# A change to a kernel

A Trainium2 kernel in raw Bass. Each change is traced through the code before it is run; then its result is given, and at the end why.

## The inputs

From the reference program:

~~~python
kernel_name = 'mk_sandwich_d2_jaxref_r8_b6bcf8'
~~~

The reference program's inputs, by name, type and shape:

~~~text
L0_attn_x: float32 [32, 256, 128]
L0_attn_W_q: float32 [64, 128]
L0_attn_W_k: float32 [64, 128]
L0_attn_W_v: float32 [1024, 128]
L0_attn_W_nudge: float32 [16, 4, 4]
L0_attn_chamber_bonus: float32 [16, 16]
L0_attn_W_out: float32 [128, 1024]
L0_attn_simple_roots: float32 [4, 4]
L0_ffn_w1_w: float32 [512, 128]
L0_ffn_w1_s: float32 [512]
L0_ffn_w2_w: float32 [512, 128]
L0_ffn_w2_s: float32 [512]
L0_ffn_h1_w: float32 [512, 512]
L0_ffn_h1_s: float32 [512]
L0_ffn_h2_w: float32 [512, 512]
L0_ffn_h2_s: float32 [512]
L0_ffn_w3_w: float32 [128, 512]
L0_ffn_w3_s: float32 [128]
L1_attn_Wi: float32 [128, 128]
L1_attn_bi: float32 [128]
L1_attn_Wh: float32 [128, 128]
L1_attn_bh: float32 [128]
L1_ffn_gate_w: float32 [128, 32]
L1_ffn_shared_gate_w: float32 [128, 256]
L1_ffn_shared_up_w: float32 [128, 256]
L1_ffn_shared_down_w: float32 [256, 128]
L1_ffn_routed_gate_w: float32 [32, 128, 256]
L1_ffn_routed_up_w: float32 [32, 128, 256]
L1_ffn_routed_down_w: float32 [32, 256, 128]
~~~

## The kernel

This version passes the check below. Parts that the changes do not touch are left out, as marked.

~~~python
from contextlib import ExitStack
import concourse.bass as bass
from concourse import mybir
F32 = mybir.dt.float32
F32R = mybir.dt.float32r
BF16 = mybir.dt.bfloat16
I32 = mybir.dt.int32
ALU = mybir.AluOpType
ACT = mybir.ActivationFunctionType
AX = mybir.AxisListType
P = 128
B, T, D = 32, 256, 128
HEADS, DH, DV = 16, 4, 64
TT = T // P
GH = 4
GROUPS = HEADS // GH
AUG = 32
# ... lines 18 to 24 stand in the diff
BANKS = 2
def wait(eng, sem, value):
    if isinstance(value, int) and value <= 0:
        return
    eng.wait_ge(sem, value)
def wait_apart(eng, sem, value, done):
    if not isinstance(value, int):
        value = eng.snap(eng.to_reg(value))
        eng.wait_ge(done, 1)
    wait(eng, sem, value)
# ... lines 35 to 40 left out
def attention_layer(nc, x, w_qk, w_v, w_rot, w_out, bonus0, bonus_step, x1_d):
    with ExitStack() as ctx:
        def sb(name, shape, dt=F32):
            return ctx.enter_context(nc.sbuf_tensor(name, shape, dt))
# ... lines 45 to 48 left out
        ident = sb("ident", [P, P])
        ident_b = sb("ident_b", [P, P], BF16)
        wqk = sb("wqk", [P, 2 * HEADS * DH])
        wv = sb("wv", [P, HEADS * DV])
        wrot = sb("wrot", [P, P])
        wout = sb("wout", [P, HEADS * DV // P, D])
# ... lines 55 to 63 stand in the diff
        mv_a = sb("mv_a", [P, TT, 2])
        ve_a = sb("ve_a", [P, TT])
        rstd_a = sb("rstd_a", [P, TT])
        xn = sb("xn", [P, TT, D])
        xnT = [sb(f"xnT{i}", [P, T]) for i in range(2)]
        sq1 = sb("sq1", [P, TT * 2 * HEADS, DH])
# ... lines 70 to 88 left out
        q5 = sb("q5", [P, TT, HEADS, DH + 1])
        k5 = sb("k5", [P, TT, HEADS, DH + 1])
        rest = [sb(f"rest{i}", [P, TT * HEADS * (DH + 1)]) for i in range(4)]
        q_part = sb("q_part", [P, 3, TT * HEADS, DH + 1], BF16)
        k_part = sb("k_part", [P, 3, TT * HEADS, DH + 1], BF16)
        q_aug = sb("q_aug", [P, TT * HEADS, AUG], BF16)
        k_aug = sb("k_aug", [P, TT * HEADS, AUG], BF16)
        q_augT = [sb(f"q_augT{i}", [P, GROUPS, T], BF16) for i in range(2)]
        k_augT = [sb(f"k_augT{i}", [P, GROUPS, T], BF16) for i in range(2)]
# ... lines 98 to 107 stand in the diff
        y_sb = sb("y_sb", [P, TT * D])
        xr = sb("xr", [P, TT, D])
        stat_y = sb("stat_y", [P, TT, 6])
# ... lines 111 to 115 left out
        score = [ps(f"score{j}", [P, 512]) for j in range(BANKS)]
        outp = ps("outp", [P, 2, T])
        total = ps("total", [P, 512])
        spread = ps("spread", [P, 2, T])
        front = ps("front", [P, 512])
        turned = ps("turned", [P, 512])
        turned_b = turned[:, :].bitcast(BF16)
        back = ps("back", [P, 512])
# ... lines 124 to 137 stand in the diff
            def row(b):
                return [v if 0 <= v < B else None for v in (b, b + 1, b + 2, b + 3, b - 1, b - 2)] + [b % 2]
            for b in range(-3, 3):
                step(*row(b))
            with eng.Fori(0, (B - 6) // 2) as i:
                for k in range(2):
                    b = 2 * i + (3 + k)
                    step(b, b + 1, b + 2, b + 3, b - 1, b - 2, 1 - k)
            for b in range(B - 3, B + 2):
# ... lines 147 to 162 stand in the diff
                                 else x[bass.ds(y, 1)].rearrange("o (i p) d -> p (o i) d", p=P)).then_inc(s["xr"], 16)
                    wait(sp, s["x1"], y + 1)
                    sp.dma_start(x1_d[:, y, :].rearrange("(i p) d -> p i d", p=P) if isinstance(y, int)
# ... lines 166 to 168 left out
            sp.wait_ge(s["x1_out"], 16 * B)
        @block.gpsimd
        def _(pool):
            def const(ins):
                const.n += 1
                ins.then_inc(s["const"], 1)
                pool.wait_ge(s["const"], const.n)
            const.n = 0
# ... lines 177 to 206 stand in the diff
                c = 0
                for k in range(3):
                    pool.tensor_scalar(parts[k], v, 1.0, 0.0, ALU.mult, ALU.add).then_inc(s[name], 1)
                    c += 1
                    if k < 2:
                        wait_apart(pool, s[name], STEPS_K * n + c, s["const"])
                        pool.tensor_tensor(rest[k + (2 if name == "qsplit" else 0)][:], v, parts[k],
                                           ALU.subtract).then_inc(s[name], 1)
                        c += 1
                        wait_apart(pool, s[name], STEPS_K * n + c, s["const"])
                        v = rest[k + (2 if name == "qsplit" else 0)][:]
            def rstd(mv, ve, out, name, n):
                wait_apart(pool, s["mv_" + name], TT * (n + 1), s["const"])
# ... lines 220 to 226 stand in the diff
                    did.c += 1
                    ins.then_inc(s["bon"], 1)
                    wait_apart(pool, s["bon"], BON * n + did.c, s["const"])
                did.c = 0
                def sig(r, w):
                    return sg[:, :, :, r:r + 1].to_broadcast([P, TT, HEADS, w])
                step_b = bond[:].rearrange("p (o h) c -> p o h c", o=1).to_broadcast([P, TT, HEADS, 8])
# ... lines 234 to 239 stand in the diff
                    t = bt[r][:].rearrange("p i h c -> p (i h) c")
                    sr = sg[:].rearrange("p i h r -> p (i h) r")[:, :, r:r + 1].to_broadcast([P, TT * HEADS, w])
                    did(pool.tensor_tensor(t, pair[:, :, :, 1], pair[:, :, :, 0], ALU.subtract))
                    did(pool.tensor_tensor(t, t, sr, ALU.mult))
# ... lines 244 to 258 stand in the diff
                    pool.tensor_scalar(rows[:, :, 0:3, :], kp[:, :, :, 0:DH], 1.0, 0.0, ALU.mult, ALU.add)
                    pool.tensor_scalar(rows[:, :, 3:5, :], kp[:, :, 0:2, 0:DH], 1.0, 0.0, ALU.mult, ALU.add)
# ... lines 261 to 274 stand in the diff
                    for lo, hi, k in ((0, 3, 0), (3, 5, 1), (5, 6, 2)):
                        pool.tensor_scalar(rows[:, :, lo:hi, :],
                                           qp[:, :, k:k + 1, 0:DH].to_broadcast([P, TT * HEADS, hi - lo, DH]),
# ... lines 278 to 330 stand in the diff
            def spread_out(z, g):
# ... lines 332 to 346 stand in the diff
                    return
                for c in pieces:
                    if c == 0:
                        wait(pe, s["y"], z)
                        wait(pe, s["val"], 4 * min(z + 3, B) if isinstance(z, int) else 4 * (z + 3))
                    wait(pe, s["onT"], GROUPS * z + c // 2 + 1)
                    for i in range(TT):
                        m = pe.matmul(back[:, i * P:(i + 1) * P], onT[1 - par][:, c, i * P:(i + 1) * P],
                                      wout[:, c, :], start=(c == 0 and i == 0), stop=(c == PAIRS_A - 1),
                                      skip_group_check=True)
                if c == PAIRS_A - 1:
                    m.then_inc(s["p_y"], 1)
            def values(f, par, k):
                if f is None:
                    return
                if k == 0:
                    wait(pe, s["y"], f - 2)
                wait(pe, s["val"], 4 * f + k)
                wait(pe, s["xnT_low"], f + 1)
                for n, (x_part, w_part) in enumerate(((0, 0), (0, 1), (1, 0))):
# ... lines 367 to 472 stand in the diff
            def copy_values(f, par, k):
# ... lines 474 to 512 stand in the diff
                    wait(act, s["q4"], n)
                    fr = front[:, T:2 * T].rearrange("p (i k h c) -> p i k h c", i=TT, k=2, c=DH)
# ... lines 515 to 522 stand in the diff
                    act.activation(y_sb[:], back[:, 0:TT * D], ACT.Copy).then_inc(s["y"], 1)
                if f is not None:
                    wait(act, s["p_qaT"], f + 1)
                    wait(act, s["p_score"], HEADS * (f - 1))
                    act.activation(q_augT[1 - par][:].rearrange("p g t -> p (g t)"), turned_b[:, :],
                                   ACT.Copy).then_inc(s["qaT"], 1)
            rounds(act, step)
        @block.vector
        def _(dve):
# ... lines 532 to 538 left out
            def rsqrt(ssg, r, nt, nu, name, n, half):
# ... lines 540 to 544 left out
                did(dve.tensor_scalar(r[0][:].bitcast(I32), ssg[:].bitcast(I32), -0.5, float(MAGIC),
                                      ALU.mult, ALU.add))
                for k in range(3):
                    w = half if k == 2 else 0.5
                    did(dve.tensor_tensor(nt[:], ssg[:], r[k][:], ALU.mult))
                    did(dve.scalar_tensor_tensor(out=nu[:], in0=nt[:], scalar=-w, in1=r[k][:], op0=ALU.mult,
# ... lines 551 to 557 stand in the diff
                wait(dve, s["p_sum"], GROUPS * (z + 1))
# ... lines 559 to 568 stand in the diff
                wait(dve, s["p_bc"], GROUPS * z + g + 1)
                wait(dve, s["raw"], GROUPS * z + g + 1)
                o = onT[1 - par][:, 2 * g:2 * g + 2, :]
                dve.tensor_tensor(o, spread[:], o, ALU.mult).then_inc(s["onT"], 1)
            def step(b, f, n, m, z, y, par):
                if f is not None:
                    wait(dve, s["ek"], f + 1)
                    wait(dve, s["bon"], BON * f)
                    dve.tensor_scalar(ek1[:], ek[:], 1.0, None, ALU.add).then_inc(s["ek1"], 1)
                    wait(dve, s["sq2"], f + 1)
                    dve.tensor_reduce(ss2[:], sq2[:], AX.X, ALU.add).then_inc(s["ss2"], 1)
# ... lines 580 to 585 left out
                if f is not None:
# ... lines 587 to 589 left out
                    dve.tensor_tensor(q5[:, :, :, 0:DH], qraw[:],
                                      r2[3][:].rearrange("p i (h o) -> p i h o", o=1)
                                      .to_broadcast([P, TT, HEADS, DH]), ALU.mult).then_inc(s["q4"], 1)
                if n is not None:
                    wait(dve, s["sq1"], n + 1)
                    dve.tensor_reduce(ss1[:], sq1[:], AX.X, ALU.add).then_inc(s["ss1"], 1)
                    dve.wait_ge(s["ss1"], n + 1)
# ... lines 597 to 602 stand in the diff
                    dve.tensor_tensor(qkn[:].rearrange("p i h c -> p (i h) c"),
                                      front[:, T:2 * T].rearrange("p (r c) -> p r c", c=DH),
                                      r1[3][:].rearrange("p (r o) -> p r o", o=1)
                                      .to_broadcast([P, TT * 2 * HEADS, DH]), ALU.mult).then_inc(s["qkn"], 1)
                if n is not None:
                    wait(dve, s["xnT_high"], n + 1)
                    wait(dve, s["p_v"], 4 * (n - 1))
                    dve.tensor_tensor(xnT_part[par][1][:], xnT[par][:], xnT_part[par][0][:].bitcast(F32),
                                      ALU.subtract).then_inc(s["xnT_low"], 1)
# ... lines 612 to 627 stand in the diff
                if m is not None:
                    wait(dve, s["xa"], 16 * (m + 1))
                    stats(xa[:].rearrange("p i d -> p (i d)"), stat_a, mv_a, "a", m)
                normalise(z, par, 3)
                if y is not None:
                    wait(dve, s["rstd_y"], y + 1)
                    for i in range(TT):
                        mm = dve.tensor_scalar(yn[:, i, :], y_sb[:, i * D:(i + 1) * D], mv_y[:, i, 0:1],
                                               rstd_y[:, i:i + 1], ALU.subtract, ALU.mult)
                    mm.then_inc(s["yn"], 1)
# ... lines 638 to 640 left out
                    dve.tensor_tensor(x1[:], yn[:], xr[:], ALU.add).then_inc(s["x1"], 1)
                if m is not None:
                    wait(dve, s["rstd_a"], m + 1)
                    wait(dve, s["p_xnT"], m)
                    for i in range(TT):
                        mm = dve.tensor_scalar(xn[:, i, :], xa[:, i, :], mv_a[:, i, 0:1], rstd_a[:, i:i + 1],
                                               ALU.subtract, ALU.mult)
                    mm.then_inc(s["xn"], 1)
                if f is not None:
                    wait(dve, s["p_kaT"], f + 1)
                    wait(dve, s["p_score"], HEADS * (f - 1))
                    dve.tensor_copy(k_augT[1 - par][:].rearrange("p g t -> p (g t)"), turned_b[:, :])\
                       .then_inc(s["kaT"], 1)
            rounds(dve, step)
CHUNK = 512
CT = CHUNK // P
# ... lines 657 to 664 left out
def mixing_layers(nc, x1_d, x3_d, w1, w2, h1, h2, w3, scales, w3_scale, wi, wh, rnn_bias, gate, sorted_d, keep):
    with ExitStack() as ctx:
        def sb(name, shape, dt=F32):
            return ctx.enter_context(nc.sbuf_tensor(name, shape, dt))
# ... lines 669 to 672 left out
        ident = sb("ident2", [P, P])
        before = sb("before", [P, P], BF16)
        ones = sb("ones", [P, P], BF16)
        pow_half = sb("pow_half2", [P, CT])
        rev = sb("rev", [P, E])
        w3_sb = sb("w3_sb", [P, HC, D])
        w1_part = [sb(f"w1_{n}", [P, HID], F32R) for n in ("high", "low")]
        w2_part = [sb(f"w2_{n}", [P, HID], F32R) for n in ("high", "low")]
        h1_part = [sb(f"h1_{n}", [P, HC, HID], F32R) for n in ("high", "low")]
        h2_part = [sb(f"h2_{n}", [P, HC, HID], F32R) for n in ("high", "low")]
# ... lines 683 to 693 left out
        xn2T_part = [sb(f"xn2T_{n}", [P, CHUNK], F32R) for n in ("high", "low")]
        th = [sb(f"th{i}", [P, CHUNK]) for i in range(2)]
        hT = [sb(f"hT{i}", [P, HC, CHUNK]) for i in range(3)]
        hT_part = [[sb(f"hT{i}_{n}", [P, HC, CHUNK], F32R) for n in ("high", "low")] for i in range(2)]
# ... lines 698 to 737 left out
        N_CONST = 11
        ctx.callback(clear, nc, list(s.values()))
        block = ctx.enter_context(nc.Block())
        def rounds(eng, step):
            def row(k, par):
# ... lines 743 to 756 left out
        def _(sp):
            for dst, src in ((w1_sb[:], w1), (w2_sb[:], w2), (wi_sb[:], wi), (wh_sb[:], wh), (gate_sb[:], gate),
# ... lines 759 to 762 left out
                sp.dma_start(dst, src).then_inc(s["w"], 16)
# ... lines 764 to 781 left out
        def _(pool):
            def const(ins):
                const.n += 1
                ins.then_inc(s["const"], 1)
                pool.wait_ge(s["const"], const.n)
            const.n = 0
            const(pool.memset(ident[:], 0.0))
            const(pool.affine_select(out=ident[:], in_=ident[:], compare_op=ALU.not_equal, fill=1.0, base=0,
                                     pattern=[[-1, P]], channel_multiplier=1))
            const(pool.memset(ones[:], 1.0))
            const(pool.affine_select(out=before[:], in_=ones[:], compare_op=ALU.is_gt, fill=0.0, base=0,
                                     pattern=[[1, P]], channel_multiplier=-1))
# ... lines 794 to 802 left out
            def low_part(c, m):
                if c is not None:
# ... lines 805 to 807 left out
                    pool.tensor_tensor(hT_part[1][1][:, m, :], hT[1][:, m, :],
                                       hT_part[1][0][:, m, :].bitcast(F32), ALU.subtract).then_inc(s["h2_low"], 1)
            def rstd(n, c):
                wait_apart(pool, s["mv" + n], CT * (c + 1), s["const"])
                pool.tensor_scalar(ve[n][:], mv[n][:, :, 1], 1.0, EPS, ALU.mult, ALU.add).then_inc(s["ve" + n], 1)
                wait_apart(pool, s["ve" + n], c + 1, s["const"])
                pool.tensor_tensor(rs[n][:], ve[n][:], pow_half[:], ALU.pow).then_inc(s["rs" + n], 1)
# ... lines 815 to 829 left out
            pool.wait_ge(s["p_y"], NC)
            pool.memset(hT[2][:], 0.0).then_inc(s["zeros"], 1)
        @block.tensor
        def _(pe):
# ... lines 834 to 837 left out
            def rnn_step(r, t):
# ... lines 839 to 841 left out
                pe.matmul(xi[:, o:o + B], wh_sb[:], state[:, prev:prev + B], start=False, stop=(t == STEPS - 1),
                          skip_group_check=True).then_inc(s["p_step"], 1)
            pe.wait_ge(s["w"], 176)
            pe.wait_ge(s["const"], N_CONST)
            pe.wait_ge(s["split"], 20)
            def step(p, a, c, v, r, h, q, par):
                if q is not None:
                    wait(pe, s["xn4"], q + 1)
                    wait(pe, s["hs"], min(q + 2, NC) if isinstance(q, int) else q + 2)
# ... lines 851 to 874 left out
                def recurrence_input():
                    if r is not None:
                        wait(pe, s["xn3T"], r + 1)
                        wait(pe, s["step"], STEPS * r)
                        pe.matmul(xi[:, :], wi_sb[:], xn3T[:], start=True, stop=False,
                                  skip_group_check=True).then_inc(s["p_xi"], 1)
# ... lines 881 to 893 left out
                def layer(w, src, first, m):
# ... lines 895 to 907 left out
                    for k in range(HC):
                        if m == 0:
                            wait(pe, s["h1_low" if first else "h2_low"], HC * c + k + 1)
                        mm = pe.matmul(main[m % 2][:, :], w[0][:, k, m * P:(m + 1) * P], src[1][:, k, :],
                                       start=False, stop=(k == HC - 1))
                    mm.then_inc(s["p_h1" if first else "p_h2"], 1)
# ... lines 914 to 945 left out
                def output(k):
                    if c is not None:
                        for m in range(HC):
                            mm = pe.matmul(yp[:, k * P:(k + 1) * P], hT[2][:, m, k * P:(k + 1) * P],
                                           w3_sb[:, m, :], start=(m == 0), stop=(m == HC - 1))
                        if k == CT - 1:
                            mm.then_inc(s["p_y"], 1)
# ... lines 953 to 972 left out
        def _(act):
            act.wait_ge(s["const"], N_CONST)
            def step(p, a, c, v, r, h, q, par):
# ... lines 976 to 1018 left out
                for m in range(HC):
# ... lines 1020 to 1024 left out
                    if c is not None:
                        rnn(2)
                        wait(act, s["p_h2"], HC * c + m + 1)
                        if m == 0:
                            wait(act, s["p_y"], c)
# ... lines 1030 to 1181 left out
def experts_layer(nc, x3_d, sorted_d, routed_d, gate_up, down, sh_gate_up, sh_down, out, keep):
    with ExitStack() as ctx:
        def sb(name, shape, dt=F32):
            return ctx.enter_context(nc.sbuf_tensor(name, shape, dt))
# ... lines 1186 to 1191 left out
        ident = sb("ident3", [P, P])
# ... lines 1193 to 1229 left out
        bank = [ps(f"bank{i}", [P, 512]) for i in range(8)]
# ... lines 1231 to 1237 left out
        N_CONST = 5
# ... lines 1239 to 1305 left out
            def const(ins):
                const.n += 1
                ins.then_inc(s["const"], 1)
                pool.wait_ge(s["const"], const.n)
# ... lines 1310 to 1518 left out
        def sb(name, shape, dt=F32):
            return ctx.enter_context(nc.sbuf_tensor(name, shape, dt))
# ... lines 1521 to 1527 left out
    w_rot = np.zeros((P, P), np.float32)
# ... lines 1529 to 1531 left out
        w_rot[q, q] = i["L0_attn_W_nudge"][h]
        w_rot[k, k] = i["L0_attn_simple_roots"].T
    bonus = i["L0_attn_chamber_bonus"].reshape(1, HEADS, 8, 2)
# ... lines 1535 to 1572 left out
~~~

## The check

Each version is built for the chip and then run in the instruction-level simulator with its race detector on. The run must end, and the outputs must be finite and agree with the reference within bounds. A version can fail by a data race, a semaphore race, a deadlock, NaN or inf, wrong values, a read of memory that it has not written, or a refusal by the build. The simulator fills memory that was never written with NaN and refuses most reads of bytes that still belong to an earlier tile.

## Change 1, to the kernel above

~~~diff
--- before.py
+++ after.py
@@ -18,7 +18,6 @@
 SC = 384
 EPS = 1e-5
 NORM_MIN2 = 1e-24
-MASKED = -1e38
 MAGIC = 0x5f3759df
 RING = 8
 PAIRS_A = HEADS // 2
@@ -55,9 +54,10 @@
         bon0 = sb("bon0", [P, HEADS, 8])
         bond = sb("bond", [P, HEADS, 8])
         pick = sb("pick", [P, GROUPS, AUG])
-        back_to = sb("back_to", [P, PAIRS_A, 2, DV])
-        mask_b = sb("mask_b", [P, P], BF16)
-        mask_f = sb("mask_f", [P, P])
+        high_row = sb("high_row", [P, HEADS])
+        back_row = sb("back_row", [P, HEADS])
+        low_row = sb("low_row", [P, HEADS])
+        low_sel = sb("low_sel", [P, 1])
         pow_half = sb("pow_half", [P, TT])
         xa = sb("xa", [P, TT, D])
         stat_a = sb("stat_a", [P, TT, 6])
@@ -98,10 +98,11 @@
         bonT = sb("bonT", [HEADS, T])
         cmax = sb("cmax", [HEADS, T])
         val = [sb(f"val{i}", [P, TT, HEADS, DV]) for i in range(2)]
-        prob = sb("prob", [P, RING, SC])
+        prob = sb("prob", [P, RING // 2, 3, 2, P])
         onT = [sb(f"onT{i}", [P, PAIRS_A, T]) for i in range(2)]
         rec = sb("rec", [P, T])
-        rec_part = [sb(f"rec_{i}", [P, T], F32R) for i in ("high", "low")]
+        rec_high = sb("rec_high", [P, T], F32R)
+        rec_both = sb("rec_both", [P, T], F32R)
         back_to_r = sb("back_to_r", [P, PAIRS_A, 2, DV], F32R)
         wv_part = [sb(f"wv_{i}", [P, HEADS * DV], F32R) for i in ("high", "low")]
         xnT_part = [[sb(f"xnT{k}_{i}", [P, T], F32R) for i in ("high", "low")] for k in range(2)]
@@ -124,14 +125,15 @@
         names = ("w", "const", "xa", "stat_a", "mv_a", "ve_a", "rstd_a", "xn", "p_xnT", "xnT", "p_qk", "sq1", "ss1",
                  "ssg1", "rsq1", "qkn", "p_qkT", "qkT", "p_rot", "sq2", "ek", "qraw", "ss2", "ssg2", "rsq2", "ek1",
                  "sg", "q4", "kcopy", "bon", "p_bonT", "bonT", "cmax", "p_cmax", "q5", "ksplit", "qsplit", "kaug",
-                 "qaug", "p_kaT", "p_qaT", "kaT", "qaT", "p_v", "val", "p_score", "prob", "p_out", "raw", "p_sum", "rec",
-                 "rec_high", "rec_low", "xnT_high", "xnT_low", "p_bc", "onT", "p_y",
+                 "qaug", "p_kaT", "p_qaT", "kaT", "qaT", "p_v", "val", "p_score", "prob", "masked", "p_out", "raw",
+                 "p_sum", "rec", "rec_high", "rec_both", "wv_split", "low_sel", "back_row", "back_r", "xnT_high", "xnT_low", "p_bc", "onT", "p_y",
                  "y", "stat_y", "mv_y", "ve_y", "rstd_y", "yn", "xr", "x1", "x1_out")
         s = {name: sem("a_" + name) for name in names}
         STEPS_K = 5
         BON = 11
         RSQ = 10
-        N_CONST = 30
+        N_IDENT = 4
+        N_CONST = 17
         ctx.callback(clear, nc, list(s.values()))
         block = ctx.enter_context(nc.Block())
         def rounds(eng, step):
@@ -147,16 +149,19 @@
                 step(*row(b))
         @block.sync
         def _(sp):
-            for dst, src in ((wqk[:], w_qk), (wv[:], w_v), (wrot[:], w_rot),
-                             (wout[:], w_out.rearrange("(c p) d -> p c d", p=P)),
-                             (bon0[:], bonus0.to_broadcast([P, HEADS, 8])),
-                             (bond[:], bonus_step.to_broadcast([P, HEADS, 8]))):
-                sp.dma_start(dst, src).then_inc(s["w"], 16)
+            def weights():
+                for dst, src in ((wqk[:], w_qk), (wrot[:], w_rot), (wv[:], w_v),
+                                 (bon0[:], bonus0.to_broadcast([P, HEADS, 8])),
+                                 (bond[:], bonus_step.to_broadcast([P, HEADS, 8])),
+                                 (wout[:], w_out.rearrange("(c p) d -> p c d", p=P))):
+                    sp.dma_start(dst, src).then_inc(s["w"], 16)
             def step(b, f, n, m, z, y, par):
                 if m is not None:
                     wait(sp, s["xn"], m)
                     sp.dma_start(xa[:], x[m].rearrange("(i p) d -> p i d", p=P) if isinstance(m, int)
                                  else x[bass.ds(m, 1)].rearrange("o (i p) d -> p (o i) d", p=P)).then_inc(s["xa"], 16)
+                if isinstance(m, int) and m == 0:
+                    weights()
                 if y is not None:
                     wait(sp, s["x1"], y)
                     sp.dma_start(xr[:], x[y].rearrange("(i p) d -> p i d", p=P) if isinstance(y, int)
@@ -177,30 +182,33 @@
             const(pool.memset(ident[:], 0.0))
             const(pool.affine_select(out=ident[:], in_=ident[:], compare_op=ALU.not_equal, fill=1.0, base=0,
                                      pattern=[[-1, P]], channel_multiplier=1))
+            const(pool.memset(pow_half[:], -0.5))
             const(pool.tensor_copy(ident_b[:], ident[:]))
-            const(pool.memset(pow_half[:], -0.5))
-            const(pool.memset(q_aug[:], 0.0))
-            const(pool.memset(k_aug[:], 0.0))
-            const(pool.memset(q_aug[:, :, 27:30], 1.0))
-            const(pool.memset(k_aug[:, :, 24:27], 1.0))
-            const(pool.memset(pick[:], 0.0))
-            const(pool.memset(pick[:, :, GROUPS:], 1.0))
-            for g in range(GROUPS):
-                const(pool.memset(pick[:, g, g:g + 1], 1.0))
-            const(pool.memset(back_to[:], 0.0))
-            for q in range(PAIRS_A):
-                const(pool.affine_select(out=back_to[:, q], in_=back_to[:, q], compare_op=ALU.not_equal, fill=1.0,
-                                         base=-(2 * AUG * (q % 2) + q // 2), pattern=[[-AUG, 2], [0, DV]],
-                                         channel_multiplier=1))
-            const(pool.memset(mask_f[:], 0.0))
-            const(pool.affine_select(out=mask_f[:], in_=mask_f[:], compare_op=ALU.is_ge, fill=MASKED, base=0,
-                                     pattern=[[1, P]], channel_multiplier=-1))
-            const(pool.tensor_copy(mask_b[:], mask_f[:]))
-            pool.wait_ge(s["w"], 96)
-            const(pool.tensor_tensor(bond[:], bond[:], bon0[:], ALU.subtract))
-            const(pool.tensor_scalar(back_to_r[:], back_to[:], 1.0, 0.0, ALU.mult, ALU.add))
-            const(pool.tensor_scalar(wv_part[0][:], wv[:], 1.0, 0.0, ALU.mult, ALU.add))
-            const(pool.tensor_tensor(wv_part[1][:], wv[:], wv_part[0][:].bitcast(F32), ALU.subtract))
+            def late_constants():
+                const(pool.memset(q_aug[:], 0.0))
+                const(pool.memset(k_aug[:], 0.0))
+                const(pool.memset(q_aug[:, :, 27:30], 1.0))
+                const(pool.memset(k_aug[:, :, 24:27], 1.0))
+                for row, fill, base in ((high_row, 1.0, 0), (low_row, -1.0, -GROUPS)):
+                    const(pool.memset(row[:], 0.0))
+                    const(pool.affine_select(out=row[:].rearrange("p (g j) -> p g j", j=GH),
+                                             in_=row[:].rearrange("p (g j) -> p g j", j=GH),
+                                             compare_op=ALU.not_equal, fill=fill, base=base,
+                                             pattern=[[-1, GROUPS], [-AUG, GH]], channel_multiplier=1))
+                const(pool.memset(pick[:], 0.0))
+                flat = pick[:].rearrange("p g c -> p (g c)")
+                const(pool.memset(flat[:, 0:GROUPS * (AUG + 1) - AUG:AUG + 1], 1.0))
+                const(pool.memset(flat[:, GROUPS:GROUPS + GROUPS * (AUG + 1) - AUG:AUG + 1], 1.0))
+                const(pool.memset(pick[:, :, 2 * GROUPS:], 1.0))
+                pool.wait_ge(s["w"], 96)
+                const(pool.tensor_tensor(bond[:], bond[:], bon0[:], ALU.subtract))
+            def mask(b, p):
+                if b is None:
+                    return
+                wait_apart(pool, s["prob"], HEADS * b + 2 * p + 2, s["const"])
+                blocks = prob[:, p % (RING // 2), 0:2].rearrange("p c i q -> p (c i) q")
+                pool.affine_select(out=blocks, in_=blocks, compare_op=ALU.is_ge, fill=0.0, base=0,
+                                   pattern=[[0, 4], [1, P]], channel_multiplier=-1).then_inc(s["masked"], 1)
             def split(value, part, name, n):
                 v = value[:].rearrange("p i h c -> p (i h c)")
                 parts = [part[:, k].rearrange("p r c -> p (r c)") for k in range(3)]
@@ -220,7 +228,7 @@
                 pool.tensor_scalar(ve[:], mv[:, :, 1], 1.0, EPS, ALU.mult, ALU.add).then_inc(s["ve_" + name], 1)
                 wait_apart(pool, s["ve_" + name], n + 1, s["const"])
                 pool.tensor_tensor(out[:], ve[:], pow_half[:], ALU.pow).then_inc(s["rstd_" + name], 1)
-            def bonus(n):
+            def bonus(n, between):
                 wait_apart(pool, s["sg"], n + 1, s["const"])
                 wait_apart(pool, s["p_bonT"], n, s["const"])
                 def did(ins):
@@ -234,6 +242,7 @@
                 base_b = bon0[:].rearrange("p (o h) c -> p o h c", o=1).to_broadcast([P, TT, HEADS, 8])
                 did(pool.tensor_tensor(bt[0][:], sig(0, 8), step_b, ALU.mult))
                 did(pool.tensor_tensor(bv[0][:], bt[0][:], base_b, ALU.add))
+                between(0)
                 for r in range(1, 4):
                     pair = bv[r - 1][:].rearrange("p i h (c two) -> p (i h) c two", two=2)
                     w = 8 >> r
@@ -244,15 +253,20 @@
                     out = bv[r][:].rearrange("p i h c -> p (i h) c") if r < 3 \
                         else k5[:].rearrange("p i h c -> p (i h) c")[:, :, DH:DH + 1]
                     did(pool.tensor_tensor(out, t, pair[:, :, :, 0], ALU.add))
+                    if r != 2:
+                        between(1 if r == 1 else 2)
             def step(b, f, n, m, z, y, par):
+                if isinstance(m, int) and m == 1:
+                    late_constants()
                 if f is not None:
                     wait_apart(pool, s["qkn"], f + 1, s["const"])
                     pool.tensor_scalar(k5[:, :, :, 0:DH], qkn[:, :, HEADS:, :], 1.0, 0.0,
                                        ALU.mult, ALU.add).then_inc(s["kcopy"], 1)
-                    bonus(f)
+                    bonus(f, lambda p: mask(b, p))
                     wait_apart(pool, s["kcopy"], f + 1, s["const"])
                     wait_apart(pool, s["p_kaT"], f, s["const"])
                     split(k5, k_part, "ksplit", f)
+                    mask(b, 3)
                     wait_apart(pool, s["ksplit"], STEPS_K * (f + 1), s["const"])
                     kp = k_part[:].rearrange("p k r c -> p r k c")
                     rows = k_aug[:].rearrange("p r (m c) -> p r m c", c=DH)
@@ -261,14 +275,21 @@
                     pool.tensor_scalar(rows[:, :, 5, :], kp[:, :, 0, 0:DH], 1.0, 0.0, ALU.mult, ALU.add)
                     pool.tensor_scalar(k_aug[:, :, 27:30], kp[:, :, :, DH], 1.0, 0.0,
                                        ALU.mult, ALU.add).then_inc(s["kaug"], 1)
+                else:
+                    for p in range(4):
+                        mask(b, p)
+                mask(b, 4)
                 if y is not None:
                     rstd(mv_y, ve_y, rstd_y, "y", y)
                 if m is not None:
                     rstd(mv_a, ve_a, rstd_a, "a", m)
+                mask(b, 5)
                 if f is not None:
                     wait_apart(pool, s["q5"], f + 1, s["const"])
                     wait_apart(pool, s["p_qaT"], f, s["const"])
                     split(q5, q_part, "qsplit", f)
+                mask(b, 6)
+                if f is not None:
                     wait_apart(pool, s["qsplit"], STEPS_K * (f + 1), s["const"])
                     qp = q_part[:].rearrange("p k r c -> p r k c")
                     rows = q_aug[:].rearrange("p r (m c) -> p r m c", c=DH)
@@ -278,53 +299,52 @@
                                            1.0, 0.0, ALU.mult, ALU.add)
                     pool.tensor_scalar(q_aug[:, :, 24:27], qp[:, :, :, DH], 1.0, 0.0,
                                        ALU.mult, ALU.add).then_inc(s["qaug"], 1)
+                mask(b, 7)
             rounds(pool, step)
         @block.tensor
         def _(pe):
-            pe.wait_ge(s["const"], N_CONST)
-            pe.wait_ge(s["w"], 96)
-            def scores(b, par, *heads):
+            pe.wait_ge(s["const"], N_IDENT)
+            def scores(b, par, p):
                 if b is None:
                     return
-                for h in heads:
-                    g, j = h // GH, h % GH
-                    if h == 0:
-                        wait(pe, s["qaT"], b + 1)
-                        wait(pe, s["kaT"], b + 1)
-                    wait(pe, s["prob"], HEADS * b + max(h - BANKS + 1, 0))
-                    bank = score[h % BANKS]
-                    r = slice(AUG * j, AUG * (j + 1))
-                    pe.matmul(bank[:, 0:T], k_augT[par][r, g, 0:P], q_augT[par][r, g, :], start=True, stop=True,
-                              tile_position=(AUG * j, 0))
-                    pe.matmul(bank[:, T:SC], k_augT[par][r, g, P:T], q_augT[par][r, g, P:T], start=False,
-                              stop=True, tile_position=(AUG * j, 0), skip_group_check=True)
-                    for o in (0, T):
-                        m = pe.matmul(bank[:, o:o + P], ident_b[:], mask_b[:], start=False, stop=True,
-                                      skip_group_check=True)
-                    m.then_inc(s["p_score"], 1)
-            def weighted(b, par, p):
-                if b is None:
-                    return
+                g = p // 2
                 if p == 0:
-                    wait(pe, s["val"], 4 * (b + 1))
-                wait(pe, s["prob"], HEADS * b + 2 * p + 2)
-                wait(pe, s["raw"], GROUPS * b + p // 2)
-                for k, (q, w) in enumerate(((slice(0, T), slice(0, T)), (slice(P, T), slice(T, SC)))):
+                    wait(pe, s["qaT"], b + 1)
+                    wait(pe, s["kaT"], b + 1)
+                wait(pe, s["prob"], HEADS * b + 2 * p)
+                for k in range(2):
                     for i in range(2):
-                        h = 2 * p + i
-                        m = pe.matmul(outp[DV * i:DV * (i + 1), p % 2, q], val[par][:, k, h, :],
-                                      prob[:, h % RING, w], start=(k == 0), stop=(k == 1),
-                                      tile_position=(0, DV * i), skip_group_check=True)
-                m.then_inc(s["p_out"], 1)
-            def sums(b, g):
+                        j = 2 * (p % 2) + i
+                        r = slice(AUG * j, AUG * (j + 1))
+                        to = score[i][:, P:2 * P] if k else \
+                            score[i][:, 0:4 * P].rearrange("p (c q) -> p c q", q=P)[:, 0:3:2, :]
+                        m = pe.matmul(to, k_augT[par][r, g, k * P:(k + 1) * P], q_augT[par][r, g, k * P:T],
+                                      start=True, stop=True, tile_position=(AUG * j, 0), skip_group_check=True)
+                        if k == 1:
+                            m.then_inc(s["p_score"], 1)
+            def weighted(b, par, g):
                 if b is None:
                     return
                 if g == 0:
+                    wait(pe, s["val"], 4 * (b + 1))
                     wait(pe, s["rec"], b)
-                for k, (q, w) in enumerate(((slice(0, T), slice(0, T)), (slice(P, T), slice(T, SC)))):
+                wait(pe, s["masked"], PAIRS_A * b + 2 * g + 2)
+                wait(pe, s["raw"], GROUPS * b + g)
+                def weights(h, k):
+                    pair = prob[:, h // 2 % (RING // 2)]
+                    return pair[:, 1, h % 2, :] if k else pair[:, 0:3:2, h % 2, :]
+                for p in (2 * g, 2 * g + 1):
+                    for k in range(2):
+                        for i in range(2):
+                            h = 2 * p + i
+                            m = pe.matmul(outp[DV * i:DV * (i + 1), p % 2, k * P:T], val[par][:, k, h, :],
+                                          weights(h, k), start=(k == 0), stop=(k == 1),
+                                          tile_position=(0, DV * i), skip_group_check=True)
+                m.then_inc(s["p_out"], 1)
+                for k in range(2):
                     for j in range(GH):
-                        m = pe.matmul(total[AUG * j:AUG * (j + 1), q], pick[:, g, :],
-                                      prob[:, (GH * g + j) % RING, w], start=(g == 0 and k == 0),
+                        m = pe.matmul(total[AUG * j:AUG * (j + 1), k * P:T], pick[:, g, :],
+                                      weights(GH * g + j, k), start=(g == 0 and k == 0),
                                       stop=(g == GROUPS - 1 and k == 1), tile_position=(0, AUG * j),
                                       skip_group_check=True)
                 m.then_inc(s["p_sum"], 1)
@@ -332,15 +352,11 @@
                 if z is None:
                     return
                 if g == 0:
-                    wait(pe, s["rec_low"], z + 1)
-                    wait(pe, s["q5"], min(z + 2, B) if isinstance(z, int) else z + 2)
-                if g == 2:
-                    wait(pe, s["q5"], min(z + 3, B) if isinstance(z, int) else z + 3)
+                    wait(pe, s["rec_both"], z + 1)
                 wait(pe, s["onT"], GROUPS * z + g)
                 for i in range(2):
-                    left = back_to_r[:, 2 * g + i].rearrange("p i d -> p (i d)")
-                    pe.matmul(spread[:, i, :], left, rec_part[0][:], start=True, stop=False)
-                    m = pe.matmul(spread[:, i, :], left, rec_part[1][:], start=False, stop=True)
+                    m = pe.matmul(spread[:, i, :], back_to_r[:, 2 * g + i].rearrange("p i d -> p (i d)"),
+                                  rec_both[:], start=True, stop=True)
                 m.then_inc(s["p_bc"], 1)
             def output(z, par, pieces):
                 if z is None:
@@ -367,106 +383,103 @@
                     m = pe.matmul(back[:, :], xnT_part[1 - par][x_part][:, (k // 2) * P:(k // 2 + 1) * P],
                                   wv_part[w_part][:, (k % 2) * 512:(k % 2 + 1) * 512], start=(n == 0), stop=(n == 2))
                 m.then_inc(s["p_v"], 1)
+            def turn_operands(aug, name, f):
+                wait(pe, s[name + "aug"], f + 1)
+                for g in range(GROUPS):
+                    for i in range(TT):
+                        o = (g * TT + i) * P
+                        mm = pe.transpose(turned_b[:, o:o + P],
+                                          aug[:, i * HEADS + GH * g:i * HEADS + GH * (g + 1), :]
+                                          .rearrange("p h c -> p (h c)"), ident_b[:])
+                mm.then_inc(s[f"p_{name}aT"], 1)
             def step(b, f, n, m, z, y, par):
-                values(f, par, 0)
-                scores(b, par, 0, 1)
+                scores(b, par, 0)
                 if n is not None:
                     wait(pe, s["xn"], n + 1)
                     wait(pe, s["qraw"], n)
                     for i in range(TT):
                         mm = pe.transpose(front[:, i * P:(i + 1) * P], xn[:, i, :], ident[:])
                     mm.then_inc(s["p_xnT"], 1)
-                values(f, par, 1)
-                scores(b, par, 2, 3)
+                weighted(z, 1 - par, 3)
+                if isinstance(f, int) and f == 0:
+                    pe.wait_ge(s["const"], N_CONST)
+                    pe.wait_ge(s["back_r"], 1)
+                    pe.wait_ge(s["wv_split"], 2)
+                scores(b, par, 1)
+                values(f, par, 0)
                 if n is not None:
+                    if isinstance(n, int) and n == 0:
+                        pe.wait_ge(s["w"], 96)
                     wait(pe, s["xnT"], n + 1)
                     for i in range(TT):
                         mm = pe.matmul(front[:, T + i * P:T + (i + 1) * P], xnT[par][:, i * P:(i + 1) * P], wqk[:],
                                        start=True, stop=True)
                     mm.then_inc(s["p_qk"], 1)
+                values(f, par, 1)
+                scores(b, par, 2)
                 spread_out(z, 0)
                 weighted(b, par, 0)
-                scores(b, par, 4, 5)
-                weighted(b, par, 1)
-                sums(b, 0)
+                scores(b, par, 3)
                 values(f, par, 2)
-                scores(b, par, 6, 7)
                 spread_out(z, 1)
-                scores(b, par, 8, 9)
-                weighted(b, par, 2)
-                values(f, par, 3)
-                weighted(b, par, 3)
-                sums(b, 1)
                 if f is not None:
                     wait(pe, s["bon"], BON * (f + 1))
-                    wait(pe, s["q5"], f)
-                    if z is not None:
-                        wait(pe, s["onT"], GROUPS * z + 2)
+                    wait(pe, s["qaT"], f)
                     for i in range(TT):
-                        mm = pe.matmul(spread[0:HEADS, 0, i * P:(i + 1) * P], k5[:, i, :, DH], ident[:],
+                        mm = pe.matmul(turned[0:HEADS, i * P:(i + 1) * P], k5[:, i, :, DH], ident[:],
                                        start=True, stop=True)
                     mm.then_inc(s["p_bonT"], 1)
-                scores(b, par, 10, 11)
+                values(f, par, 3)
+                scores(b, par, 4)
+                weighted(b, par, 1)
+                spread_out(z, 2)
+                scores(b, par, 5)
                 if n is not None:
                     wait(pe, s["qkn"], n + 1)
                     for i in range(TT):
                         mm = pe.transpose(front[:, i * P:(i + 1) * P], qkn[:, i].rearrange("p h c -> p (h c)"),
                                           ident[:])
                     mm.then_inc(s["p_qkT"], 1)
-                weighted(b, par, 4)
-                output(z, par, range(0, 4))
                 if f is not None:
                     wait(pe, s["cmax"], f + 1)
                     for i in range(TT):
-                        mm = pe.matmul(spread[:, 1, i * HEADS:(i + 1) * HEADS], cmax[:, i * P:(i + 1) * P],
+                        mm = pe.matmul(turned[:, T + i * HEADS:T + (i + 1) * HEADS], cmax[:, i * P:(i + 1) * P],
                                        ident[0:HEADS, 0:HEADS], start=True, stop=True)
                     mm.then_inc(s["p_cmax"], 1)
-                weighted(b, par, 5)
-                sums(b, 2)
-                spread_out(z, 2)
-                scores(b, par, 12, 13)
+                output(z, par, range(0, 4))
+                scores(b, par, 6)
                 if n is not None:
                     wait(pe, s["qkT"], n + 1)
                     for i in range(TT):
                         mm = pe.matmul(front[:, T + i * P:T + (i + 1) * P], qkT[:, i * P:(i + 1) * P], wrot[:],
                                        start=True, stop=True)
                     mm.then_inc(s["p_rot"], 1)
-                def turn_operands(aug, name, last, count):
-                    wait(pe, s[name + "aug"], f + 1)
-                    wait(pe, s[last], count)
-                    for g in range(GROUPS):
-                        for i in range(TT):
-                            o = (g * TT + i) * P
-                            mm = pe.transpose(turned_b[:, o:o + P],
-                                              aug[:, i * HEADS + GH * g:i * HEADS + GH * (g + 1), :]
-                                              .rearrange("p h c -> p (h c)"), ident_b[:])
-                    mm.then_inc(s[f"p_{name}aT"], 1)
+                spread_out(z, 3)
+                weighted(b, par, 2)
+                scores(b, par, 7)
                 if f is not None:
-                    turn_operands(k_aug, "k", "qaT", f)
-                spread_out(z, 3)
-                weighted(b, par, 6)
-                scores(b, par, 14, 15)
-                output(z, par, range(4, 6))
-                weighted(b, par, 7)
-                sums(b, 3)
-                output(z, par, range(6, 8))
+                    wait(pe, s["q5"], f + 1)
+                    turn_operands(k_aug, "k", f)
+                output(z, par, range(4, 8))
                 if f is not None:
-                    turn_operands(q_aug, "q", "kaT", f + 1)
+                    wait(pe, s["kaT"], f + 1)
+                    turn_operands(q_aug, "q", f)
             rounds(pe, step)
         @block.scalar
         def _(act):
-            act.wait_ge(s["const"], N_CONST)
             def weights(b, *heads):
                 if b is None:
                     return
                 for h in heads:
                     wait(act, s["p_sum"], GROUPS * b + (h - RING) // GH + 1)
                     wait(act, s["p_score"], HEADS * b + h + 1)
-                    act.activation(prob[:, h % RING, :], score[h % BANKS][:, 0:SC], ACT.Exp).then_inc(s["prob"], 1)
+                    act.activation(prob[:, h // 2 % (RING // 2), :, h % 2, :],
+                                   score[h % BANKS][:, 0:SC].rearrange("p (c q) -> p c q", q=P),
+                                   ACT.Exp).then_inc(s["prob"], 1)
             def copy_out(b, par, g):
                 if b is None:
                     return
-                wait(act, s["p_out"], PAIRS_A * b + 2 * g + 2)
+                wait(act, s["p_out"], GROUPS * b + g + 1)
                 if g == 0:
                     wait(act, s["p_y"], b - 1)
                 act.activation(onT[par][:, 2 * g:2 * g + 2, :], outp[:], ACT.Copy).then_inc(s["raw"], 1)
@@ -474,39 +487,39 @@
                 if f is None:
                     return
                 if k == 0:
-                    wait(act, s["p_out"], PAIRS_A * (f - 1))
+                    wait(act, s["p_out"], GROUPS * (f - 1))
                 wait(act, s["p_v"], 4 * f + k + 1)
                 act.activation(val[1 - par][:, k // 2, (k % 2) * 8:(k % 2) * 8 + 8, :],
                                back[:, :].rearrange("p (h v) -> p h v", h=8), ACT.Copy).then_inc(s["val"], 1)
             def step(b, f, n, m, z, y, par):
-                copy_values(f, par, 0)
                 weights(b, 0, 1)
                 if n is not None:
                     wait(act, s["p_xnT"], n + 1)
                     wait(act, s["p_v"], 4 * (n - 1))
                     act.activation(xnT[par][:], front[:, 0:T], ACT.Copy).then_inc(s["xnT"], 1)
-                copy_values(f, par, 1)
+                copy_out(z, 1 - par, 3)
                 weights(b, 2, 3)
+                copy_values(f, par, 0)
                 if n is not None:
                     wait(act, s["p_qk"], n + 1)
                     wait(act, s["ss1"], n)
                     act.activation(sq1[:].rearrange("p r c -> p (r c)"), front[:, T:2 * T],
                                    ACT.Square).then_inc(s["sq1"], 1)
+                copy_values(f, par, 1)
+                weights(b, 4, 5)
                 if n is not None:
                     act.wait_ge(s["xnT"], n + 1)
                     act.activation(xnT_part[par][0][:], xnT[par][:], ACT.Copy).then_inc(s["xnT_high"], 1)
-                weights(b, 4, 5)
                 copy_out(b, par, 0)
+                weights(b, 6, 7)
                 copy_values(f, par, 2)
-                weights(b, 6, 7)
+                copy_values(f, par, 3)
                 weights(b, 8, 9)
-                copy_values(f, par, 3)
                 copy_out(b, par, 1)
                 weights(b, 10, 11)
                 if n is not None:
                     wait(act, s["p_qkT"], n + 1)
                     act.activation(qkT[:], front[:, 0:T], ACT.Copy).then_inc(s["qkT"], 1)
-                copy_out(b, par, 2)
                 weights(b, 12, 13)
                 if n is not None:
                     wait(act, s["p_rot"], n + 1)
@@ -515,8 +528,8 @@
                     act.activation(ek[:], fr[:, :, 1], ACT.Exp, scale=-3.0).then_inc(s["ek"], 1)
                     act.activation(sq2[:], fr[:, :, 0], ACT.Square).then_inc(s["sq2"], 1)
                     act.activation(qraw[:], fr[:, :, 0], ACT.Copy).then_inc(s["qraw"], 1)
+                copy_out(b, par, 2)
                 weights(b, 14, 15)
-                copy_out(b, par, 3)
                 if z is not None:
                     wait(act, s["p_y"], z + 1)
                     wait(act, s["yn"], z)
@@ -551,7 +564,21 @@
                                                  op1=ALU.mult))
                     did(dve.scalar_tensor_tensor(out=r[k + 1][:], in0=nu[:], scalar=3 * w, in1=r[k][:],
                                                  op0=ALU.add, op1=ALU.mult))
-            dve.wait_ge(s["const"], N_CONST)
+            def constants():
+                dve.wait_ge(s["w"], 96)
+                dve.tensor_copy(wv_part[0][:], wv[:]).then_inc(s["wv_split"], 1)
+                dve.wait_ge(s["wv_split"], 1)
+                dve.tensor_tensor(wv_part[1][:], wv[:], wv_part[0][:].bitcast(F32),
+                                  ALU.subtract).then_inc(s["wv_split"], 1)
+                dve.wait_ge(s["const"], N_CONST)
+                dve.tensor_tensor(back_row[:], high_row[:], low_row[:], ALU.subtract).then_inc(s["back_row"], 1)
+                dve.wait_ge(s["back_row"], 1)
+                dve.tensor_copy(back_to_r[:].rearrange("p q i d -> p (q i) d"),
+                                back_row[:].rearrange("p (h o) -> p h o", o=1).to_broadcast([P, HEADS, DV]))\
+                   .then_inc(s["back_r"], 1)
+                dve.tensor_reduce(low_sel[:], low_row[:], AX.X, ALU.add).then_inc(s["low_sel"], 1)
+                dve.wait_ge(s["low_sel"], 1)
+            dve.wait_ge(s["const"], N_IDENT)
             def reciprocal(z):
                 if z is None:
                     return
@@ -559,10 +586,10 @@
                 wait(dve, s["p_bc"], GROUPS * z)
                 dve.reciprocal(rec[:], total[:, 0:T]).then_inc(s["rec"], 1)
                 dve.wait_ge(s["rec"], z + 1)
-                dve.tensor_copy(rec_part[0][:], rec[:]).then_inc(s["rec_high"], 1)
+                dve.tensor_copy(rec_high[:], rec[:]).then_inc(s["rec_high"], 1)
                 dve.wait_ge(s["rec_high"], z + 1)
-                dve.tensor_tensor(rec_part[1][:], rec[:], rec_part[0][:].bitcast(F32),
-                                  ALU.subtract).then_inc(s["rec_low"], 1)
+                dve.scalar_tensor_tensor(out=rec_both[:], in0=rec_high[:].bitcast(F32), scalar=low_sel[:, 0:1],
+                                         in1=rec[:], op0=ALU.mult, op1=ALU.add).then_inc(s["rec_both"], 1)
             def normalise(z, par, g):
                 if z is None:
                     return
@@ -597,6 +624,8 @@
                     dve.tensor_scalar(ssg1[:], ss1[:], NORM_MIN2, None, ALU.max).then_inc(s["ssg1"], 1)
                     dve.wait_ge(s["ssg1"], n + 1)
                 normalise(z, par, 0)
+                if isinstance(n, int) and n == 0:
+                    constants()
                 if n is not None:
                     rsqrt(ssg1, r1, nt1, nu1, "rsq1", n, 0.5)
                     wait(dve, s["kcopy"], n)
@@ -612,16 +641,16 @@
                 normalise(z, par, 1)
                 if f is not None:
                     wait(dve, s["p_bonT"], f + 1)
-                    dve.tensor_copy(bonT[:], spread[0:HEADS, 0, :]).then_inc(s["bonT"], 1)
+                    dve.tensor_copy(bonT[:], turned[0:HEADS, 0:T]).then_inc(s["bonT"], 1)
                     dve.wait_ge(s["bonT"], f + 1)
                     wait(dve, s["p_cmax"], f)
                     dve.tensor_tensor_scan(out=cmax[:], data0=bonT[:], data1=bonT[:], initial=bonT[:, 0:1],
                                            op0=ALU.max, op1=ALU.max).then_inc(s["cmax"], 1)
+                normalise(z, par, 2)
                 if f is not None:
                     wait(dve, s["p_cmax"], f + 1)
-                    dve.tensor_scalar(q5[:, :, :, DH], spread[:, 1, 0:TT * HEADS].rearrange("p (i h) -> p i h", i=TT),
+                    dve.tensor_scalar(q5[:, :, :, DH], turned[:, T:T + TT * HEADS].rearrange("p (i h) -> p i h", i=TT),
                                       -1.0, None, ALU.mult).then_inc(s["q5"], 1)
-                normalise(z, par, 2)
                 if y is not None:
                     wait(dve, s["y"], y + 1)
                     stats(y_sb, stat_y, mv_y, "y", y)
~~~

### Trace

**1. The hunks, in order.**
- MASKED is dropped. `back_to`, `mask_b` and `mask_f` go; `high_row`, `back_row`, `low_row` and `low_sel` come.
- `prob` becomes [P,4,3,2,P]; `rec_part` becomes `rec_high` and `rec_both`.
- Semaphores `masked`, `rec_both`, `wv_split`, `low_sel`, `back_row` and `back_r` are new. N_IDENT=4, N_CONST=17.
- SP loads the weights after the first `xa` load.
- Pool: constants are split in two, `mask(b,p)` is new, and masks are placed inside `bonus` and `step`.
- PE: `scores` goes by pair. `weighted` goes by group and absorbs `sums`. `spread_out` uses one matmul per pair. Bonus transposes move from bank `spread` to `turned`. The step is reordered, with group 3 of a batch run one step later.
- ACT: new `prob` layout, per-group `p_out`, reordered copies.
- DVE: `constants()`, `rec_both`, reads of `turned`, and `normalise(z,2)` before q5.

**2. Constant counts.** Early: memset, select, pow_half, ident_b = 4. Late: 4 memsets on the aug tiles, 2×2 for the rows, 4 for `pick` (memset, two strided, tail), 1 for `bond` = 13. The sum is 17, equal to N_CONST. Late constants run at m=1 (b=-2), while DVE `constants()` runs at n=0, also b=-2. SP issued the weights at b=-3, so neither wait depends on a later step. The six DMAs share `w`, but every wait asks for all 96.

**3. Who writes each constant before its first read?** At n=0 PE waits `w` 96 before `wqk`. At f=0 it waits const 17, back_r 1 and wv_split 2, before `values(0)`, the first `pick`, and the first `back_to_r`. `low_sel` is waited on inside `constants()`, ahead of `reciprocal(0)`. Pool waits 96 before `bond`, then uses `bon0`. Identity reads follow N_IDENT. ACT loses its const wait, and none of its printed reads is of a constant tile; its first work needs `p_xnT`. Closed.

**4. Are the row patterns right?** `high_row` fills where p - g - 32j = 0, so head 4g+j is marked at partition 32j+g. `low_row` puts -1 at 32j+4+g. `back_row` has 1 at both. `pick` flat indices 0:100:33 give 0,33,66,99 and 4:104:33 give 4,37,70,103: columns g and 4+g of group g; columns 8 and up are ones. So total rows 32j+g and 32j+4+g both hold the head's sum, and no row ends at zero. `low_sel` is -1 on rows 4..7 of each quadrant, hence `rec_both` is rec (rounded to F32R) in the first and rec - rec_high in the second. One matmul over both rows adds high and low. Values agree with the old two matmuls.

**5. Score and prob layout.** For k=0 the destination is blocks 0 and 2 (columns 0..127, 256..383), 256 elements against q 0..T. For k=1 it is block 1 against q P..T. ACT reads columns 0..383 as three blocks, all written. `weights(h,0)` takes blocks 0 and 2, `weights(h,1)` block 1: the same mapping. The mask covers blocks 0 and 1 of both heads, both diagonal, keeping q - key ≥ 0; block 2 (keys 0..127, queries 128..255) needs none. Does the second start=True damage the first result? The Trainium skill's PSUM page says `first_mm` clears bits, not data, and nothing accumulates in these banks. Row tiles j and j+1 go to `score[0]` and `score[1]`, different banks; reuse by the next pair waits for `prob` 16b+2p.

**6. Can exp of unmasked future keys become inf?** The running maximum excludes future keys, so an exponent may be positive. It overflows only if the bonus exceeds that maximum by about 88. The bonus interpolates inputs whose scale is left out. The select replaces rather than multiplies, so a finite large value leaves no trace. This remains a small risk.

**7. Ring of four pairs.** ACT at h=0 waits p_sum 4b-1, which covers group 2 of b-1 (heads 8..11, same slots). h=4 waits 4b, covering the deferred group 3; h=8 waits 4b+1; h=12 waits 4b+2. `p_sum` follows `weighted`, which waits `masked` 8b+2g+2, so the select is finished too. `mask(b,p)` waits prob 16b+2p+2, both heads of the pair. Trips b=0 (mask 0: 2), b=5 (mask 3: 88) and b=31 (mask 7: 512) match 16 increments per batch.

**8. Accumulation in `outp` and `total`.** Pair 2g finishes its k=0 and k=1 before pair 2g+1's start clears bits, and the pairs use different columns. Each quadrant of `total` starts only at g=0,k=0. The PSUM page makes zero regions per bank × quadrant, so the four column tiles are independent. `weighted(b,0)` waits `rec` b, so DVE has read the old total; each group waits raw 4b+g before overwriting `outp`.

**9. Parity of the deferred group.** `weighted(z,1-par,3)` reads val[1-par]. `copy_values(f)` writes that buffer after p_out 4(f-1)=4b, which includes group 3 of z. `copy_out(z,1-par,3)` fills onT[1-par] slots 6:8 and `normalise(z,3)` waits raw 4z+4. At b=32, z=31 still runs it. Closed.

**10. Bank `turned`.** The bonus transpose waits qaT f, so ACT has read the last operands, and PE had already waited kaT. DVE reads 0:T before `cmax`, and PE waits cmax f+1 before writing columns T..T+31. The k turn waits q5 f+1, the q turn kaT f+1. No engine overlaps another in this bank. `spread` now has only pairs; its waits onT 4z+g cover DVE's read, and the removed q5 waits guarded uses that are gone.

**11. Deadlock in a middle step.** Pool's bonus needs masks 0..2, hence scores 0..2; PE waits `bon` only after scores 3. `weighted(b,0)` needs masks 0,1, inside bonus. `weighted(b,1)` needs mask 3, after the k split, whose p_kaT f is old. DVE reaches cmax before `normalise(z,2)`. PE issues `spread_out(z,2)` before waiting cmax, and `spread_out(z,3)` after it. `weighted(b,2)` needs masks 4,5, the latter after rstd y and m; their stats follow q5, whose p_cmax PE issued already. Mask 6 needs scores 6, issued before; qaug precedes mask 7. ACT copies values 0,1 before weights 4,5, as PE issues values 0,1 before scores 2; values 3 needs copy 2, after weights 6,7 and scores 3, also earlier. `copy_out(b,2)` needs weighted 2, ahead of scores 7. The output waits val 4(z+3)=4(f+1), reached by copy 3. No cycle.

**12. Remaining.** `xnT_high` writes after p_v 4(n-1), which covers the last user of its parity. `rec_both` is rewritten after p_bc 4z. Bonus increments stay 2+9=11. SBUF shrinks. Matmuls pairing a [P,2,P] operand with a 256-column one match in element count; the builder's shape check is not printed. Extra snapped waits on Pool cost registers, also not shown.

**13. Weighing.** No fault is found. The riskiest access is Pool's in-place select on `prob` between ACT and PE, closed by `wait(pe, s["masked"], PAIRS_A * b + 2 * g + 2)`. Residual doubts are exp overflow and builder limits. The forecast is a pass.

Verdict before the run: it passes the check (chance of passing: 83 in 100).

### Result

The version passed the check. It also gave the right result on a Trainium2 chip.

## Why change 1 passed

A near version deadlocked:

~~~text
DeadlockException: Deadlock detected!
simulate(): machine quiescent with 47 timeline(s) still parked — deadlock:
  core 0 I-1232: parked on SemWait { wait: SyncWait { sync_type: semaphore, id: 115, ant_name: Some("a_qkn"), wait_mode: sem_ge_imm, wait_value: Some(1), wait_reg: None }, receive_overhead_ns: 29 }
  core 0 I-196: parked on SemWait { wait: SyncWait { sync_type: semaphore, id: 104, ant_name: Some("a_mv_a"), wait_mode: sem_ge_imm, wait_value: Some(4), wait_reg: None }, receive_overhead_ns: 35 }
[cut]
~~~

From that version to this one:

~~~diff
--- before.py
+++ after.py
@@ -134,5 +134,5 @@
         RSQ = 10
         N_IDENT = 4
-        N_CONST = 18
+        N_CONST = 17
         ctx.callback(clear, nc, list(s.values()))
         block = ctx.enter_context(nc.Block())
~~~

The easiest place to break is the constant count. The change splits Pool's constants into an early and a late part, and `N_CONST` must not exceed the number of `const(...)` calls. Early: `ident` twice, `pow_half` and `ident_b`, giving 4. Late: 4 aug memsets, 4 for `high_row` and `low_row`, 4 for `pick` and 1 for `bond`, giving 13. The sum is 17, as `N_CONST = 17` says.

The near version says 18. Semaphore `const` then stops at 17, and `dve.wait_ge(s["const"], N_CONST)` in `constants()` never passes. That call stands at n=0, before `rsqrt(ssg1, ...)`, the `qkn` product and `stats(...)` for m=1. So `a_qkn` never reaches 1, which likely parks PE at `wait(pe, s["qkn"], n + 1)`. `a_mv_a` never reaches 4 = `TT * (n + 1)` for batch 1, which likely parks Pool in `rstd`. The printed part names these two waits and not the `const` wait, which is traced from the code. The rule comes from the code: a wait value must not exceed the increments that can arrive. Late constants have no cycle of their own, since `wait_ge(s["w"], 96)` on Pool needs only DMAs that SP issued one step earlier.

The trace in hindsight. The forecast was right. Step 2 decided it: 4 + 13 = 17, recounted, with the weights issued at b=-3, before the waits of b=-2. Steps 7 and 11 close the ring and the order of masks, scores and copies; their values recount, such as 88 for b=5, mask 3 and 512 for b=31, mask 7. Step 6 rested on an input scale that is left out, and step 12 on unprinted builder limits for shapes and registers. The pass settles both for these inputs and this build: no inf from exp of the unmasked future keys reached the outputs, and the operands were accepted. The correct run on the chip is reported separately.

To carry over. When one-time constants are split, moved or replaced, recount every counted call with its loop trips against the value each engine waits for. A threshold one too high stops the engine that waits, and the printed part of the message may show only later semaphores.
